# A change to a kernel

A Trainium2 kernel in Tile for eight cores. Each change is traced through the code before it is run; then its result is given, and at the end why.

## The inputs

From the reference program:

~~~python
kernel_name = 'mk_adj_resnorm_d2_adj_r2_6a0649'
~~~

The reference program's inputs, by name, type and shape, before any split over the cores:

~~~text
x: bfloat16 [2048, 256]
adj: bfloat16 [2048, 2048]
L1_gnn_W_sa: bfloat16 [256, 256]
L1_gnn_a_sa: bfloat16 [1, 512]
L1_gnn_W_gcnb: bfloat16 [256, 256]
L1_gnn_b_gcnb: bfloat16 [256]
L1_gnn_Wa: bfloat16 [1, 512]
L1_gnn_ba: bfloat16 [1]
L1_gnn_Wb: bfloat16 [1, 512]
L1_gnn_bb: bfloat16 [1]
~~~

## The kernel

This version passes the check below.

~~~python
from concourse import bass, mybir
from concourse.libnrt import PhysicalAddress, get_dma_mask_from_physical, logical_to_physical_core_id
F32 = mybir.dt.float32
BF16 = mybir.dt.bfloat16
ALU = mybir.AluOpType
ACT = mybir.ActivationFunctionType
ENG = mybir.EngineType
PSUM = bass.MemoryType.PSUM
GROUPS = [list(range(8))]
D = 256
PIECES = ((0, 0, 64), (0, 64, 128), (1, 0, 64), (1, 64, 128))
def input_shard_spec():
    return {"adj": (("core_a", "core_b", "hbm"), None)}
def kernel(tc, ins, outs):
    nc = tc.nc
    x, adj = ins["x"], ins["adj"]
    W_sa, a_sa = ins["L1_gnn_W_sa"], ins["L1_gnn_a_sa"]
    W_g, b_g = ins["L1_gnn_W_gcnb"], ins["L1_gnn_b_gcnb"]
    Wa, ba, Wb, bb = ins["L1_gnn_Wa"], ins["L1_gnn_ba"], ins["L1_gnn_Wb"], ins["L1_gnn_bb"]
    out = outs[0]
    V, S, G, T = nc.vector, nc.scalar, nc.gpsimd, nc.tensor
    AX = mybir.AxisListType.X
    with tc.tile_pool(name="c", bufs=1) as cp, tc.tile_pool(name="w", bufs=2) as wp, tc.tile_pool(
        name="ps", bufs=1, space=PSUM
    ) as pp, tc.manual_schedule(engines={ENG.PE, ENG.DVE, ENG.Activation, ENG.SP, ENG.Pool}):
        a0c = [cp.tile([128, 512], BF16, name=f"a0c{c}") for c in range(4)]
        a1h = [cp.tile([128, 1024], BF16, name=f"a1h{c}") for c in range(2)]
        a_nat = [[a[:] for a in a0c], [a1h[c // 2][:, (c % 2) * 512 : (c % 2 + 1) * 512] for c in range(4)]]
        m_nat = [[cp.tile([128, 512], BF16, name=f"m_nat{t}{c}") for c in range(4)] for t in range(2)]
        x_sb = [cp.tile([128, n, 257], BF16, name=f"x_sb{c}") for c, n in enumerate((4, 4, 4, 2, 2))]
        x_loc = cp.tile([128, 2, D], BF16, name="x_loc")
        wsa = cp.tile([128, 2, D], BF16, name="wsa")
        wsaT = cp.tile([128, 2, D], BF16, name="wsaT")
        wg = cp.tile([128, 2, 258], BF16, name="wg")
        wr2 = cp.tile([128, 2, 2], BF16, name="wr2")
        bab = cp.tile([1, 2], BF16, name="bab")
        bg_all = cp.tile([128, D], BF16, name="bg_all")
        a_col = cp.tile([128, 4], BF16, name="a_col")
        ones_m = cp.tile([128, 128], BF16, name="ones_m")
        ident = cp.tile([128, 128], BF16, name="ident")
        eps = cp.tile([128, 2], F32, name="eps")
        NH = cp.tile([128, 1], F32, name="NH")
        warm = cp.tile([128, 512], BF16, name="warm")
        at = cp.tile([128, 16, 256], BF16, name="at")
        nt = cp.tile([128, 16, 256], BF16, name="nt")
        edge = cp.tile([128, 16, 256], BF16, name="edge")
        eraw = cp.tile([128, 16, 256], BF16, name="eraw")
        sl_sb = cp.tile([128, 256], F32, name="sl_sb")
        et = cp.tile([128, 16, 256], BF16, name="et")
        x1p = [cp.tile([128, 258], BF16, name=f"x1p{t}") for t in range(2)]
        x1a = [cp.tile([128, 8, 128], BF16, name=f"x1a{t}") for t in range(2)]
        x1b = [cp.tile([128, 8, 130], BF16, name=f"x1b{t}") for t in range(2)]
        x1t = cp.tile([128, 2, 256], BF16, name="x1t")
        sr = [x1b[t][:, :, 128:130].bitcast(F32) for t in range(2)]
        msr = [cp.tile([128, 8, 1], F32, name=f"msr{t}") for t in range(2)]
        th = cp.tile([128, 2, 2], F32, name="th")
        sg = cp.tile([128, 2, 2], F32, name="sg")
        rat = cp.tile([128, 2], F32, name="rat")
        mul = cp.tile([128, 2], F32, name="mul")
        sgb = cp.tile([128, 2], F32, name="sgb")
        isg = cp.tile([128, 2], F32, name="isg")
        den = cp.tile([128, 2], F32, name="den")
        ca = cp.tile([128, 2], F32, name="ca")
        wl = cp.tile([128, 2], BF16, name="wl")
        pe = cp.tile([128, 2], F32, name="pe")
        uA = cp.tile([128, 2, 256], BF16, name="uA")
        dj = cp.tile([128, 2], F32, name="dj")
        hp = [cp.tile([128, 258], BF16, name=f"hp{t}") for t in range(2)]
        hg = [cp.tile([128, 8, 258], BF16, name=f"hg{t}") for t in range(2)]
        o_loc = [cp.tile([128, D], BF16, name=f"o_loc{t}") for t in range(2)]
        og = [cp.tile([128, 8, D], BF16, name=f"og{t}") for t in range(2)]
        V.memset(warm[:], 0.0)
        for c in range(5):
            V.memset(x_sb[c][:, :, 256:257], 1.0)
        V.memset(eps[:], 1e-5)
        V.memset(NH[:], -0.5)
        for t in range(2):
            V.memset(hp[t][:, 256:258], 1.0)
        V.memset(og[1][:], 0.0)
        xv = x.rearrange("(j p) d -> p j d", p=128)
        def load_a0(eng, c):
            eng.dma_start(a_nat[0][c], adj[0:128, c * 512 : (c + 1) * 512])
        def load_a1(eng, c):
            eng.dma_start(a1h[c][:], adj[128:256, c * 1024 : (c + 1) * 1024])
        def load_x(eng, c):
            lo, n = 4 * c if c < 4 else 14, x_sb[c].shape[1]
            eng.dma_start(x_sb[c][:, :, 0:256], xv[:, lo : lo + n, :])
        load_a0(nc.sync, 0)
        load_a0(S, 2)
        load_a0(nc.sync, 1)
        load_a0(S, 3)
        S.preload_act_table_set("natural_log_exp_and_others")
        load_a1(nc.sync, 0)
        load_a1(nc.sync, 1)
        load_x(nc.sync, 0)
        load_x(nc.sync, 1)
        load_x(nc.sync, 2)
        load_x(nc.sync, 3)
        load_x(nc.sync, 4)
        pid = nc.sync.partition_id()
        nc.sync.dma_start(x_loc[:], x[bass.ds(pid * 256, 256), :].rearrange("(t p) d -> p t d", t=2))
        nc.sync.dma_start(wsa[:], W_sa.rearrange("(k p) d -> p k d", p=128))
        G.memset(ident[:], 1.0)
        G.affine_select(
            out=ident[:], in_=ident[:], pattern=[[1, 128]], compare_op=ALU.is_equal, fill=0.0, base=0,
            channel_multiplier=-1,
        )
        G.memset(ones_m[:], 1.0)
        G.memset(og[0][:], 0.0)
        coll = tc.collective(
            replica_groups=GROUPS,
            shared_outs=[x1a[0][:], x1b[0][:], x1a[1][:], x1b[1][:], hg[0][:], hg[1][:], og[0][:], og[1][:]], sems=10,
        )
        cc = coll.__enter__()
        with nc.allow_non_contiguous_dma(reason="tiny"):
            nc.sync.dma_start(a_col[:], a_sa.rearrange("o (b p) -> (o p) b", p=128))
            for n, W in ((0, Wa), (1, Wb)):
                wv = W.rearrange("o (h k p) -> (o p) h k", p=128, k=2)
                nc.sync.dma_start(wg[:, :, 256 + n], wv[:, 0, :])
                nc.sync.dma_start(wr2[:, :, n], wv[:, 1, :])
            nc.sync.dma_start(bg_all[:], b_g.rearrange("(o n) -> o n", o=1).to_broadcast([128, D]))
            nc.sync.dma_start(wg[:, :, 0:256], W_g.rearrange("(k p) d -> p k d", p=128))
            nc.sync.dma_start(bab[:, 0:1], ba.rearrange("(o n) -> o n", o=1))
            nc.sync.dma_start(bab[:, 1:2], bb.rearrange("(o n) -> o n", o=1))
        def bank(name, n, dt=F32):
            return pp.tile([128, 512], dt, name=name, tag=f"b{n}")
        def warmup(n, w):
            for _ in range(n):
                T.matmul(w, warm[:, 0:128], warm[:, 0 : w.shape[-1]], start=True, stop=True, skip_group_check=True)
        trs, trs_at = {}, {}
        def a_tr(t, g, n, eng=S):
            tr = bank(f"tr{t}{g}", n)
            trs[t, g] = tr
            for q in range(4):
                T.matmul(
                    tr[:, q * 128 : (q + 1) * 128], a_nat[t][g][:, q * 128 : (q + 1) * 128], ident[:],
                    start=(q == 0), stop=(q == 3), skip_group_check=True,
                )
            js, sl = slice(4 * g, 4 * g + 4), slice(t * 128, (t + 1) * 128)
            trs_at[t, g] = lambda e: (e.copy if e is S else e.tensor_copy)(
                at[:, js, sl], tr[:].rearrange("p (q i) -> p q i", q=4)
            )
            if eng is not None:
                trs_at[t, g](eng)
        def m_tr(t, g, eng):
            tr = trs[t, g]
            for q in range(4):
                T.matmul(
                    tr[:, q * 128 : (q + 1) * 128], m_nat[t][g][:, q * 128 : (q + 1) * 128], dg[t][:],
                    start=False, stop=(q == 3), skip_group_check=True,
                )
            if eng is not None:
                nt_evac(t, g, eng)
        def nt_evac(t, g, eng):
            js, sl = slice(4 * g, 4 * g + 4), slice(t * 128, (t + 1) * 128)
            (S.copy if eng is S else V.tensor_copy)(nt[:, js, sl], trs[t, g][:].rearrange("p (q i) -> p q i", q=4))
        def mm1(t, g, qs=range(4)):
            for q in qs:
                j = 4 * g + q
                T.matmul(
                    acc[t][:, 0:257], nt[:, j, t * 128 : (t + 1) * 128],
                    x_sb[g][:, q, :] if j < 14 else x_sb[4][:, j - 14, :],
                    start=(g == (0, 2)[t] and q == 0), stop=(g == (3, 1)[t] and q == 3),
                )
        srl = [x1p[t][:, 256:258].bitcast(F32) for t in range(2)]
        r_rep = cp.tile([128, 128], BF16, name="r_rep")
        cn = [cp.tile([128, 4], F32, name=f"cn{t}") for t in range(2)]
        dg = [cp.tile([128, 128], BF16, name=f"dg{t}") for t in range(2)]
        rr = [cp.tile([128, 1], F32, name=f"rr{t}") for t in range(2)]
        def count(t, c):
            V.tensor_scalar(
                out=m_nat[t][c][:], in0=a_nat[t][c], scalar1=0.0, scalar2=0.0, op0=ALU.is_gt, op1=ALU.add,
                accum_out=cn[t][:, c : c + 1],
            )
        def ratio(t):
            cj = wp.tile([128, 4], F32, name="cj")
            cm = wp.tile([128, 1], F32, name="cm")
            V.tensor_scalar(
                out=cj[:], in0=cn[t][:], scalar1=2.5e-25, scalar2=0.0, op0=ALU.max, op1=ALU.add, accum_out=cm[:]
            )
            G.tensor_tensor(out=rr[t][:], in0=cm[:], in1=NH[:], op=ALU.pow)
        def diag(t):
            V.tensor_scalar(out=dg[t][:], in0=ident[:], scalar1=rr[t][:], scalar2=None, op0=ALU.mult)
        def big(t, g, eng=V):
            js, sl = slice(4 * g, 4 * g + 4), slice(t * 128, (t + 1) * 128)
            if eng is V:
                eng.tensor_scalar(
                    out=edge[:, js, sl], in0=at[:, js, sl], scalar1=0.0, scalar2=None, op0=ALU.not_equal
                )
            else:
                eng.tensor_scalar(
                    out=edge[:, js, sl], in0=at[:, js, sl], scalar1=0.0, scalar2=0.0, op0=ALU.is_equal,
                    op1=ALU.is_equal,
                )
        def ln1(t, fill=()):
            w = wp.tile([128, D], F32, name="w")
            deg = acc[t][:, 256:257]
            V.scalar_tensor_tensor(
                out=w[:], in0=x_loc[:, t, :], scalar=deg, in1=acc[t][:, 0:256], op0=ALU.mult, op1=ALU.add
            )
            e2 = wp.tile([128, 1], F32, name="e2")
            V.tensor_scalar(out=e2[:], in0=deg, scalar1=deg, scalar2=1e-5, op0=ALU.mult, op1=ALU.mult)
            st = wp.tile([128, 6], F32, name="st")
            mv = wp.tile([128, 2], F32, name="mv")
            V.bn_stats(out=st[:], in_=w[:])
            V.bn_aggr(out=mv[:], in_=st[:])
            for f in fill:
                f()
            lv = wp.tile([128, 1], F32, name="lv")
            rs = wp.tile([128, 1], F32, name="rs")
            S.activation(lv[:], mv[:, 1:2], ACT.Ln, bias=e2[:])
            S.activation(rs[:], lv[:], ACT.Exp, scale=-0.5)
            def dot():
                d = wp.tile([128, 1], F32, name="dot")
                junk = wp.tile([128, D], F32, name="junk")
                V.scalar_tensor_tensor(
                    out=junk[:], in0=w[:], scalar=mv[:, 0:1], in1=mi[:, 0:256], op0=ALU.subtract, op1=ALU.mult,
                    accum_out=d[:],
                )
                return d
            if t == 1:
                d = dot()
            for lo, hi in ((0, 128), (128, 256)):
                V.tensor_scalar(
                    out=x1p[t][:, lo:hi], in0=w[:, lo:hi], scalar1=mv[:, 0:1], scalar2=rs[:],
                    op0=ALU.subtract, op1=ALU.mult,
                )
            if t == 0:
                d = dot()
            V.tensor_scalar(out=srl[t], in0=d[:], scalar1=rs[:], scalar2=None, op0=ALU.mult)
        incs = {}
        def send(s, dst, src):
            incs[s] = incs.get(s, 0) + cc.remote_dma_broadcast_einops(
                dst, src, remote_sem=cc.sems[s], repeat="R p f -> S p R f"
            )
        def left_a(t):
            sl = slice(t * 128, (t + 1) * 128)
            tx = bank("tx", 5 if t == 0 else 4, BF16)
            for k in range(2):
                T.transpose(tx[:, k * 128 : (k + 1) * 128], x1p[t][:, k * 128 : (k + 1) * 128], ident[:])
            (S.copy if t == 0 else V.tensor_copy)(x1t[:, :, sl], tx[:, 0:256].rearrange("p (k i) -> p k i", k=2))
        def left_b(t):
            for k in range(2):
                T.matmul(
                    sl_ps[:, t * 128 : (t + 1) * 128], wl[:, k : k + 1].to_broadcast([128, 128]), x1t[:, k, t * 128 : (t + 1) * 128],
                    start=(k == 0), stop=(k == 1), skip_group_check=True,
                )
        def left_c(t):
            S.copy(sl_sb[:, t * 128 : (t + 1) * 128], sl_ps[:, t * 128 : (t + 1) * 128])
        wps = bank("wps", 0)
        warmup(4, wps[:])
        warmup(1, wps[:, 0:128])
        for g in (0, 2, 1, 3):
            a_tr(0, g, 1 + g)
            count(0, g)
        ratio(0)
        count(1, 0)
        diag(0)
        a_tr(1, 0, 6)
        a_tr(1, 1, 5, eng=None)
        count(1, 1)
        count(1, 2)
        count(1, 3)
        ratio(1)
        m_tr(0, 0, S)
        m_tr(0, 2, S)
        m_tr(0, 1, V)
        m_tr(0, 3, None)
        a_tr(1, 2, 7)
        a_tr(1, 3, 0, eng=None)
        nt_evac(0, 3, S)
        trs_at[1, 3](S)
        mt = [cp.tile([128, 4, 128], BF16, name=f"mt{g}") for g in range(2)]
        hi = slice(128, 256)
        def positive(g):
            V.tensor_scalar(out=mt[g][:], in0=at[:, 4 * g : 4 * g + 4, hi], scalar1=0.0, scalar2=None, op0=ALU.is_gt)
        def scaled(eng, g):
            eng.tensor_tensor(
                out=mt[g][:], in0=mt[g][:], in1=r_rep[:].rearrange("p (o i) -> p o i", o=1).to_broadcast([128, 4, 128]),
                op=ALU.mult,
            )
        def summed(eng, g):
            eng.tensor_tensor(
                out=nt[:, 4 * g : 4 * g + 4, hi], in0=mt[g][:], in1=at[:, 4 * g : 4 * g + 4, hi], op=ALU.add
            )
        positive(0)
        diag(1)
        trs_at[1, 1](V)
        positive(1)
        acc = [bank("acc0", 1), None]
        mm1(0, 0)
        mm1(0, 1)
        rp = bank("rp", 2)
        T.matmul(rp[:, 0:128], ones_m[:], dg[1][:], start=True, stop=True)
        S.copy(r_rep[:], rp[:, 0:128])
        scaled(G, 1)
        summed(G, 1)
        scaled(V, 0)
        big(0, 2)
        m_tr(1, 2, S)
        mm1(0, 2)
        mm1(0, 3)
        m_tr(1, 3, S)
        acc[1] = bank("acc1", 6)
        mm1(1, 2, (0, 1))
        wtp = bank("wtp", 2, BF16)
        for b in range(2):
            for k in range(2):
                T.transpose(
                    wtp[:, (2 * b + k) * 128 : (2 * b + k + 1) * 128], wsa[:, k, b * 128 : (b + 1) * 128], ident[:]
                )
        S.copy(wsaT[:], wtp[:].rearrange("p (b d) -> p b d", b=2))
        mm1(1, 2, (2, 3))
        mm1(1, 3)
        mi = bank("mi", 3)
        for b in range(2):
            T.matmul(
                mi[:, 0:256], a_col[:, 2 + b : 3 + b].to_broadcast([128, 128]), wsaT[:, b, :], start=(b == 0),
                stop=(b == 1),
            )
        ln1(0, fill=(lambda: summed(V, 0), lambda: big(0, 1), lambda: big(0, 3)))
        mm1(1, 0)
        mm1(1, 1, (0, 1))
        left_a(0)
        mm1(1, 1, (2, 3))
        send(0, x1a[0][:], x1p[0][:, 0:128])
        send(1, x1b[0][:].bitcast(F32), x1p[0][:, 128:258].bitcast(F32))
        big(0, 0, G)
        def decay(t):
            S.activation(dj[:, t : t + 1], srl[t], ACT.Exp, scale=-0.01)
            S.activation(hp[t][:, 256:257], srl[t], ACT.Exp, scale=-0.01)
        phs = [None, None]
        def project(t):
            ph = phs[t] = bank("ph", 2)
            for k in range(2):
                T.matmul(
                    ph[:, 0:256], x1t[:, k, t * 128 : (t + 1) * 128], wsa[:, k, :], start=(k == 0), stop=(k == 1)
                )
        def share(t):
            S.activation(hp[t][:, 0:256], phs[t][:, 0:256], ACT.Copy, scale=dj[:, t : t + 1])
        wlp = bank("wlp", 4)
        for k in range(2):
            for b in range(2):
                T.matmul(
                    wlp[:, k : k + 1], wsaT[:, b, k * 128 : (k + 1) * 128], a_col[:, b : b + 1],
                    start=(k == 0 and b == 0), stop=(b == 1), skip_group_check=True,
                )
        S.copy(wl[:], wlp[:, 0:2])
        decay(0)
        xmean = wp.tile([128, 1], F32, name="xmean")
        xj = wp.tile([128, D], BF16, name="xj")
        S.activation(xj[:], x1p[0][:, 0:256], ACT.Copy, scale=-1.0 / D, accum_out=xmean[:])
        fbs = [bank("fb0", 1), bank("fb1", 7)]
        for t in range(2):
            T.matmul(fbs[t][:, 256:258], ones_m[0:1, :], bab[:], start=True, stop=False, skip_group_check=True)
        project(0)
        sl_ps = bank("sl_ps", 5)
        left_b(0)
        UA = bank("UA", 0)
        def xs(t, r, k):
            return x1a[t][:, r, :] if k == 0 else x1b[t][:, r, 0:128]
        def mma(t, k):
            for r in range(8):
                T.matmul(
                    UA[:, k * 256 : (k + 1) * 256], xs(t, r, k), at[:, 2 * r + t, :],
                    start=(t == 0 and r == 0 and k == 0), stop=(t == 1 and r == 7), skip_group_check=True,
                )
        opened = set()
        def mme(t, h, rs, stop=False):
            for r in rs:
                T.matmul(
                    UE[h][:, 0:257], et[:, 2 * r + t, h * 128 : (h + 1) * 128], hg[t][:, r, 0:257],
                    start=h not in opened, stop=stop and r == rs[-1], skip_group_check=True,
                )
                opened.add(h)
        def escale(t):
            G.tensor_scalar(out=msr[t][:], in0=sr[t], scalar1=-0.99, scalar2=None, op0=ALU.mult)
        def eexp(t, r, h):
            j, sl = 2 * r + t, slice(h * 128, (h + 1) * 128)
            S.activation(eraw[:, j, sl], sl_sb[:, sl], ACT.Exp, bias=msr[t][:, r, :], scale=-0.99)
        def four(ap, t, r, h, n=4):
            return ap[:, 2 * r + t : 2 * (r + n) + t - 1 : 2, h * 128 : (h + 1) * 128]
        scs = {}
        def esum(eng, t, r, h, lo=0, n=4):
            if lo == 0:
                scs[t, r, h] = wp.tile([128, 4, 128], F32, name=f"sc{t}{r}{h}", bufs=1)
            left = sl_sb[:, h * 128 : (h + 1) * 128].rearrange("p (o i) -> p o i", o=1)
            eng.tensor_tensor(
                out=scs[t, r, h][:, lo : lo + n], in0=left.to_broadcast([128, n, 128]),
                in1=sr[t][:, r + lo : r + lo + n, :].to_broadcast([128, n, 128]), op=ALU.add,
            )
        def eexp4(t, r, h):
            S.activation(four(eraw, t, r, h), scs[t, r, h][:], ACT.Exp, scale=-0.99)
        def emin(t, r, h, n=4):
            V.tensor_tensor(
                out=four(et, t, r, h, n), in0=four(eraw, t, r, h, n), in1=four(edge, t, r, h, n), op=ALU.min
            )
        for i, ap in ((0, x1a[0]), (1, x1b[0])):
            cc.wait_inc(cc.sems[i], incs[i], acquire=[ap[:]])
        def mma_k(t, k, rs):
            for r in rs:
                T.matmul(
                    UA[:, k * 256 : (k + 1) * 256], xs(t, r, k), at[:, 2 * r + t, :],
                    start=(t == 0 and r == 0 and k == 0), stop=(t == 1 and r == 7), skip_group_check=True,
                )
        mma_k(0, 0, range(0, 8))
        escale(0)
        ln1(1)
        left_c(0)
        share(0)
        slc = bank("slc", 3)
        def columns(t):
            for k in range(2):
                T.matmul(
                    slc[:, t : t + 1], x1t[:, k, t * 128 : (t + 1) * 128], wl[:, k : k + 1],
                    start=(t == 0 and k == 0), stop=(k == 1), skip_group_check=True,
                )
            for k in range(2):
                T.matmul(
                    fbs[t][:, 256:258], x1t[:, k, t * 128 : (t + 1) * 128], wr2[:, k, :], start=False, stop=False,
                    skip_group_check=True,
                )
        for r in range(4):
            eexp(0, r, 0)
        send(3, x1a[1][:], x1p[1][:, 0:128])
        send(4, x1b[1][:].bitcast(F32), x1p[1][:, 128:258].bitcast(F32))
        send(2, hg[0][:], hp[0][:])
        mma_k(0, 1, range(0, 6))
        big(1, 0)
        left_a(1)
        big(1, 1)
        mma_k(0, 1, range(6, 8))
        columns(0)
        esum(G, 0, 4, 0)
        big(1, 2)
        big(1, 3)
        left_b(1)
        left_c(1)
        decay(1)
        project(1)
        for i, ap in ((3, x1a[1]), (4, x1b[1]), (2, hg[0])):
            cc.wait_inc(cc.sems[i], incs[i], acquire=[ap[:]])
        mma(1, 0)
        columns(1)
        mma(1, 1)
        UE = [bank("UE0", 6), bank("UE1", 4)]
        esum(G, 0, 0, 1)
        share(1)
        eexp4(0, 4, 0)
        send(5, hg[1][:], hp[1][:])
        cc.wait_inc(cc.sems[5], incs[5], acquire=[hg[1][:]])
        esum(V, 0, 4, 1)
        emin(0, 0, 0)
        esum(G, 1, 4, 0)
        esum(G, 1, 0, 1)
        esum(G, 1, 4, 1)
        esum(V, 1, 0, 0)
        eexp4(0, 4, 1)
        emin(0, 4, 0)
        eexp4(0, 0, 1)
        emin(0, 4, 1)
        eexp4(1, 0, 0)
        V.tensor_copy(uA[:], UA[:].rearrange("p (k i) -> p k i", k=2))
        emin(1, 0, 0)
        eexp4(1, 4, 0)
        emin(1, 4, 0)
        emin(0, 0, 1)
        S.activation(pe[:], slc[:, 0:2], ACT.Exp, scale=0.01)
        eexp4(1, 0, 1)
        emin(1, 0, 1)
        V.tensor_scalar(out=pe[:], in0=pe[:], scalar1=1e-5, scalar2=None, op0=ALU.mult)
        mme(0, 0, range(0, 8))
        for t in range(2):
            sl = slice(t * 128, (t + 1) * 128)
            for k in range(2):
                T.matmul(
                    fbs[t][:, 0:258], uA[:, k, sl], wg[:, k, :], start=False, stop=(k == 1), skip_group_check=True
                )
        mme(1, 0, range(0, 8), stop=True)
        for t in range(2):
            S.activation(th[:, t, :], fbs[t][:, 256:258], ACT.Exp, scale=-1.0)
        fc = [wp.tile([128, D], F32, name=f"fc{t}") for t in range(2)]
        S.copy(fc[0][:], fbs[0][:, 0:256])
        G.tensor_tensor(out=fc[0][:], in0=fc[0][:], in1=bg_all[:], op=ALU.add)
        eexp4(1, 4, 1)
        S.preload_act_table_set("exp_and_others")
        V.tensor_scalar(out=sg[:], in0=th[:], scalar1=1e15, scalar2=1.0, op0=ALU.min, op1=ALU.add)
        V.reciprocal(sgb[:], sg[:, :, 1])
        V.tensor_scalar(out=isg[:], in0=sg[:, :, 0], scalar1=2.0, scalar2=None, op0=ALU.mult)
        V.tensor_tensor(out=rat[:], in0=sg[:, :, 0], in1=sgb[:], op=ALU.mult)
        emin(1, 4, 1, 2)
        mme(0, 1, range(0, 8))
        mme(1, 1, range(0, 4))
        y2s = [None, None]
        rss = [wp.tile([128, 1], F32, name=f"rs2{t}") for t in range(2)]
        tsum, nmean, cv = [wp.tile([128, 1], F32, name=n) for n in ("tsum", "nmean", "cv")]
        def weight(t):
            for dst, k in ((mul, rat), (den, isg)):
                V.scalar_tensor_tensor(
                    out=dst[:, t : t + 1], in0=UE[t][:, 256:257], scalar=pe[:, t : t + 1], in1=k[:, t : t + 1],
                    op0=ALU.add, op1=ALU.mult,
                )
        def mix(t):
            t2 = wp.tile([128, D], F32, name="t2")
            V.scalar_tensor_tensor(
                out=t2[:], in0=fc[t][:], scalar=mul[:, t : t + 1], in1=UE[t][:, 0:256], op0=ALU.mult, op1=ALU.add
            )
            y2s[t] = t2
        def gate(t):
            V.reciprocal(ca[:, t : t + 1], den[:, t : t + 1])
            t3 = wp.tile([128, D], F32, name="t3")
            if t == 0:
                S.activation(t3[:], y2s[t][:], ACT.Tanh, scale=ca[:, t : t + 1], accum_out=tsum[:])
                G.tensor_scalar(
                    out=nmean[:], in0=tsum[:], scalar1=-0.5 / D, scalar2=xmean[:], op0=ALU.mult, op1=ALU.add
                )
                G.tensor_tensor(out=cv[:], in0=nmean[:], in1=nmean[:], op=ALU.mult)
                G.tensor_tensor(out=cv[:], in0=eps[:, 0:1], in1=cv[:], op=ALU.subtract)
            else:
                S.activation(t3[:], y2s[t][:], ACT.Tanh, scale=ca[:, t : t + 1])
            y2s[t] = t3
        def residual(t):
            y2 = wp.tile([128, D], F32, name="y2")
            V.scalar_tensor_tensor(
                out=y2[:], in0=y2s[t][:], scalar=0.5, in1=x1p[t][:, 0:256], op0=ALU.mult, op1=ALU.add
            )
            y2s[t] = y2
        def moments0():
            sq = wp.tile([128, D], F32, name="sq")
            ysum = wp.tile([128, 1], F32, name="ysum")
            S.activation(sq[:], y2s[0][:], ACT.Square, scale=1.0 / 16.0, accum_out=ysum[:])
            weight(1)
            mix(1)
            gate(1)
            S.preload_act_table_set("sqrt_and_others")
            v = wp.tile([128, 1], F32, name="v2")
            G.tensor_tensor(out=v[:], in0=ysum[:], in1=cv[:], op=ALU.add)
            G.tensor_tensor(out=rss[0][:], in0=v[:], in1=NH[:], op=ALU.pow)
        def finish0():
            V.tensor_scalar(
                out=o_loc[0][:], in0=y2s[0][:], scalar1=nmean[:], scalar2=rss[0][:], op0=ALU.add, op1=ALU.mult
            )
        def tail1():
            st = wp.tile([128, 6], F32, name="st2")
            mv = wp.tile([128, 2], F32, name="mv2")
            V.bn_stats(out=st[:], in_=y2s[1][:])
            V.bn_aggr(out=mv[:], in_=st[:])
            sd = wp.tile([128, 1], F32, name="sd2")
            S.activation(sd[:], mv[:, 1:2], ACT.Sqrt, bias=eps[:, 0:1])
            V.reciprocal(rss[1][:], sd[:])
            V.tensor_scalar(
                out=o_loc[1][:], in0=y2s[1][:], scalar1=mv[:, 0:1], scalar2=rss[1][:], op0=ALU.subtract, op1=ALU.mult
            )
        weight(0)
        mix(0)
        gate(0)
        emin(1, 6, 1, 2)
        mme(1, 1, range(4, 8), stop=True)
        V.tensor_tensor(out=fc[1][:], in0=fbs[1][:, 0:256], in1=bg_all[:], op=ALU.add)
        residual(0)
        moments0()
        finish0()
        residual(1)
        tail1()
        ov = out.rearrange("(r t p) d -> t p r d", p=128, t=2)
        nc.sync.dma_start(ov[0][:, 0], o_loc[0][:])
        for arm in tc.SwitchCoreId([ENG.Pool, ENG.SP]):
            me = arm.logical % 8
            dst = logical_to_physical_core_id(arm.logical - me, arm.node_id_4, trn_type="TRN2")
            pa = PhysicalAddress.from_phys(dst, node_id=arm.node_id_4)
            mask = get_dma_mask_from_physical(arm.pa.phys % 128, dst)
            if me != 0:
                for i, (t, lo, hi) in enumerate(PIECES):
                    cc.remote_dma(
                        og[t][lo:hi, me, :], o_loc[t][lo:hi, :], remote_sem=cc.sems[6 + i], pid=pa.pnc,
                        routing_id=pa.rid, dma_engine_mask=mask,
                    )
            if me == 0:
                G.dma_start(ov[1][:, 0], o_loc[1][:])
                total = 0
                for r in range(1, 8):
                    src = logical_to_physical_core_id(arm.logical - me + r, arm.node_id_4, trn_type="TRN2")
                    total += bin(get_dma_mask_from_physical(src, dst)).count("1")
                for i, (t, lo, hi) in enumerate(PIECES):
                    cc.wait_inc(cc.sems[6 + i], total, acquire=[og[t][lo:hi]])
                for i, (t, lo, hi) in enumerate(PIECES):
                    nc.sync.dma_start(ov[t][lo:hi, 1:8], og[t][lo:hi, 1:8])
        coll.__exit__(None, None, None)
~~~

## The check

Each version is built for the chip and then run in the instruction-level simulator with its race detector on. The run must end, and the outputs must be finite and agree with the reference within bounds. A version can fail by a data race, a semaphore race, a deadlock, NaN or inf, wrong values, a read of memory that it has not written, or a refusal by the build. The simulator fills memory that was never written with NaN and refuses most reads of bytes that still belong to an earlier tile. Tile gives a tile its slot at its first write; tiles of one tag take their slots in the order in which the code first writes them, while other ready work may be reordered; a deadlock over slots is found when the kernel is built. The race detector takes semaphore waits and drains, with what follows from them, as order. Queue order serves between TensorE's matmuls and transposes, except in the row-tile case below; on another engine it does not order a compute instruction's write after an earlier compute instruction's read, whatever the distance. It also counts as data races, when nothing orders them, two engines on one PSUM bank and 32-partition quadrant, reads included; two matmuls from different row tiles of one tiling mode into one bank and quadrant; and two Pool instructions in which different Q7 cores both read or both write the same 16 partitions, the cores being counted from each operand's start partition. A wait on an engine's compute instruction covers its earlier compute instructions. Most reads of SBUF or PSUM bytes last written under another tensor's name are refused, padding included.

## Change 1, to the kernel above

~~~diff
--- before.py
+++ after.py
@@ -109,7 +109,7 @@
         G.memset(og[0][:], 0.0)
         coll = tc.collective(
             replica_groups=GROUPS,
-            shared_outs=[x1a[0][:], x1b[0][:], x1a[1][:], x1b[1][:], hg[0][:], hg[1][:], og[0][:], og[1][:]], sems=10,
+            shared_outs=[x1a[0][:], x1b[0][:], x1a[1][:], x1b[1][:], hg[0][:], hg[1][:], og[0][:], og[1][:]], sems=6,
         )
         cc = coll.__enter__()
         with nc.allow_non_contiguous_dma(reason="tiny"):
@@ -572,7 +572,7 @@
             if me != 0:
                 for i, (t, lo, hi) in enumerate(PIECES):
                     cc.remote_dma(
-                        og[t][lo:hi, me, :], o_loc[t][lo:hi, :], remote_sem=cc.sems[6 + i], pid=pa.pnc,
+                        og[t][lo:hi, me, :], o_loc[t][lo:hi, :], remote_sem=cc.sems[i], pid=pa.pnc,
                         routing_id=pa.rid, dma_engine_mask=mask,
                     )
             if me == 0:
@@ -582,7 +582,7 @@
                     src = logical_to_physical_core_id(arm.logical - me + r, arm.node_id_4, trn_type="TRN2")
                     total += bin(get_dma_mask_from_physical(src, dst)).count("1")
                 for i, (t, lo, hi) in enumerate(PIECES):
-                    cc.wait_inc(cc.sems[6 + i], total, acquire=[og[t][lo:hi]])
+                    cc.wait_inc(cc.sems[i], total, acquire=[og[t][lo:hi]])
                 for i, (t, lo, hi) in enumerate(PIECES):
                     nc.sync.dma_start(ov[t][lo:hi, 1:8], og[t][lo:hi, 1:8])
         coll.__exit__(None, None, None)
~~~

### Trace

1. Hunks, in order.
 - Hunk 1: `sems=10` becomes `sems=6`; the shared tiles are unchanged.
 - Hunk 2: cores with `me != 0` signal `cc.sems[i]`, i = 0..3, where they signalled `cc.sems[6 + i]`.
 - Hunk 3: core 0 waits on `cc.sems[i]` with the same `total`.
 No tile, tag, PSUM bank, shape or engine of a data access is touched.

2. Index range. The sends use s = 0, 1, 3, 4, 2, 5, and the final loop uses i = 0, 1, 2, 3. The largest index is 5, inside six semaphores. `PIECES` has four entries, so i never reaches 4. This closes on `for i, (t, lo, hi) in enumerate(PIECES)`.

3. Who now shares a semaphore on core 0:
 - sems[0]: x1a[0] broadcast, then og[0][0:64].
 - sems[1]: x1b[0] broadcast, then og[0][64:128].
 - sems[2]: hg[0] broadcast, then og[1][0:64].
 - sems[3]: x1a[1] broadcast, then og[1][64:128].
 sems[4] and sems[5] keep a single use. On cores 1..7 no piece arrives, because the pieces go only to `dst`, the group's core 0.

4. Question: can an output increment from core r help to meet core 0's earlier wait `cc.wait_inc(cc.sems[i], incs[i], ...)`? That would release the matmuls on x1a or hg too soon. The order on core 0 in the code is: send 0, 1; wait 0, 1; send 3, 4, 2; wait 3, 4, 2; send 5; wait 5. So all four reused semaphores have their broadcast wait before `send(5, hg[1][:], hp[1][:])`.

5. Core r's side. Its piece leaves from `o_loc[t]`, computed from UE, which `mme(1, ...)` fills from `hg[1]`. That tile is acquired by `cc.wait_inc(cc.sems[5], incs[5], acquire=[hg[1][:]])`. Each of the eight cores broadcasts into its slot of hg[1], and the wait is for the full `incs[5]`, so core 0's send 5 must have arrived. The Trainium skill's page on DMA says that only the full increment means the data has landed.

6. The chain for i = 3: core 0 wait 3, core 0 send 5, core r wait 5, mme, o_loc[1], the remote write of piece 3, and its increment of sems[3]. The same chain serves i = 0, 1 and 2. Its first link needs wait and send on one in-order queue of core 0.

7. Is that link also given by data? Partly. `hp[1]` comes from `share(1)`, whose input is `project(1)`; `project(1)` stands before `mma(1, 0)`, so data alone does not put wait 3 or wait 2 before send 5. The queue must do it. The engine of `cc.wait_inc` and of the broadcast is not printed. The switch names only `[ENG.Pool, ENG.SP]`, and its arms contain `cc.remote_dma`, `cc.wait_inc`, `G.dma_start` and `nc.sync.dma_start`, so the collective calls fit Pool or SP. With both on one of them under manual scheduling, a blocking wait holds back the later send. The DMA page states that waits happen on the issuing sequencer before dispatch.

8. Question: is the second wait met by leftover counts? If `wait_inc` compared the absolute value, `total` could be met in part by the broadcast's own `incs[i]`, and og would be read early. The call takes an amount of increments: both `incs[i]` and `total` are amounts accumulated for one phase. Read as "this many more", the second threshold on sems[0] is incs[0] + total, or total after a subtraction. The helper's body is left out, so this rests on its name and arguments.

9. Mixed increments at the second wait. At incs[0] + total every increment of both phases is needed, so no subset can meet it. The seven senders each give the bit count of their mask, and `total` sums r = 1..7, as before. Core 0's `me` is 0, so it sends no piece to itself.

10. Data of og. The memsets of og precede the collective's start, and the senders fill slots 1..7. Core 0 reads `og[t][lo:hi, 1:8]` after all four waits. No byte or order changes here apart from the semaphore number.

11. Deadlock. The final waits still depend on pieces sent without condition by cores 1..7, and no core waits for core 0's output. No cycle is added.

12. Weighing. The riskiest new access is the early increment of sems[3] or sems[2], whose broadcast waits come last before reuse. It is closed by `send(5, ...)` following those waits and by wait 5 preceding every o_loc. What remains is the unseen engine and the counting of `wait_inc`; a fault there would be a semaphore race. The forecast is a pass.

Verdict before the run: it passes the check (chance of passing: 70 in 100).

### Result

The version failed with a semaphore race.

~~~text
concourse.bass_interp.WorkerRaceCondition: Worker process crashed during simulation: 1 (exit code 1)
Worker 1 raised bass_rust.SemaphoreRace: core 7 (I-654) increments semaphore 103:collective_2_88 from 16 to 24 and is ordered neither after PE (I-9762)'s wait for it >= 16 nor after core 0 (I-466) (incremented it to 2), core 7 (I-466) (incremented it to 4), core 3 (I-466) (incremented it to 6), core 4 (I-466) (incremented it to 8), core 2 (I-466) (incremented it to 10), core 5 (I-466) (incremented it to 12), core 6 (I-466) (incremented it to 14), core 1 (I-466) (incremented it to 16), which that wait counted: on hardware it may land first and be what that wait saw instead.
~~~

## Trying a fix

The message: core 7's I-654 takes a semaphore from 16 to 24, unordered against a PE wait for 16, which counted eight cores' I-466 at 2 each. `cc.wait_inc` holds no queue, so step 7's link fails. On core 0, `hp[1]` needs `project(1)`, which precedes PE's first reads of `x1a[1]` (sems[3]) and `hg[0]` (sems[2]). Send 5 can therefore release core 7's piece before those waits. Hunk 2's `cc.sems[i]` set this off for i = 2 and 3; semaphore 103 is likely one of them. A repair needs semaphores whose PE wait precedes `project(1)`: only sems[0] and sems[1], through both `mma_k(0, ...)` passes. Index t puts two pieces on each, so one wait for `2 * total` per og tile is needed; separate waits would mix their counts.

~~~diff
--- before.py
+++ after.py
@@ -573,5 +573,5 @@
                 for i, (t, lo, hi) in enumerate(PIECES):
                     cc.remote_dma(
-                        og[t][lo:hi, me, :], o_loc[t][lo:hi, :], remote_sem=cc.sems[i], pid=pa.pnc,
+                        og[t][lo:hi, me, :], o_loc[t][lo:hi, :], remote_sem=cc.sems[t], pid=pa.pnc,
                         routing_id=pa.rid, dma_engine_mask=mask,
                     )
@@ -582,6 +582,6 @@
                     src = logical_to_physical_core_id(arm.logical - me + r, arm.node_id_4, trn_type="TRN2")
                     total += bin(get_dma_mask_from_physical(src, dst)).count("1")
-                for i, (t, lo, hi) in enumerate(PIECES):
-                    cc.wait_inc(cc.sems[i], total, acquire=[og[t][lo:hi]])
+                for t in range(2):
+                    cc.wait_inc(cc.sems[t], 2 * total, acquire=[og[t][:]])
                 for i, (t, lo, hi) in enumerate(PIECES):
                     nc.sync.dma_start(ov[t][lo:hi, 1:8], og[t][lo:hi, 1:8])
~~~

PE's waits on sems[0] and sems[1] precede `project(1)`, `share(1)` and send 5, which every piece follows. Waits of Pool and DVE on sems[1] are safe too, since the pieces come after the increments they count. The new risk is the count: seven senders post two pieces per tile, which gives `2 * total` beyond the broadcast, and each final wait needs all of it. Padding of the other arms is unseen. A pass is likely. Chance of passing: 84 in 100.

The patched version passed the check.

The run confirms that the pieces can reuse sems[0] and sems[1] under six semaphores; it was not a chip run. The patch cures the fault for the check. It gives up the separate release of each tile's two halves: either store now waits for both. The try's "A repair needs" is too strong: `block_collective=True` on the waits before send 5 would hold that send, untested. Slots 0 and 1 are ordered, so semaphore 103 must be slot 2 or 3.

## Why change 1 failed

The rule, from the message: an increment must be ordered after an earlier wait on its slot, or after the increments which that wait counted. Before the change `cc.sems[6 + i]` gave each piece a slot with no earlier wait.

No printed line shows a piece, many stages later, overtaking the broadcasts, and the detector reports an unordered remote increment whether it lands before or after the wait.

On a chip. Only the checker objects to this; by the code and the pages no harm to the result on a chip follows (not run).

The trace in hindsight. Step 7 went wrong: "a blocking wait holds back the later send". It had just found that data does not order waits 2 and 3 before send 5, then let an assumed queue wait close the gap.

Steps 4 and 6 lean on the same text order, and step 12 repeats it. Step 10's "after all four waits" is text order too: each read of `og` waits for the count of the piece it reads. Step 6's claim that one chain serves all four slots is false: slots 0 and 1 are ordered through PE's own earlier reads, which is what the patched version uses. Step 9 tests only the second wait, where every count is needed; the first wait is the one that a piece could help to meet. Step 8's cumulative reading agrees with the message.

To carry over. When a collective semaphore is reused for a later phase, trace each remote increment back by data to the engine instruction that really waits on the earlier count, or to the increments which that wait counted. For the slots in `cc.sems`, the place of `cc.wait_inc` in the text does not by itself order a later send that does not depend on the acquired buffers, unless it is called with `block_collective=True`.
